# A change to a kernel

A Trainium2 kernel in raw Bass. Each change is traced through the code before it is run; then its result is given, and at the end why.

## The inputs

From the reference program:

~~~python
kernel_name = 'mk_conv_attn_hybrid_d2_conv_nchw768_r4_f5f95c'
~~~

The reference program's inputs, by name, type and shape:

~~~text
x: float32 [8, 192, 16, 16]
L0_conv_conv_w: float32 [192, 220]
L0_conv_conv_b: float32 [192]
L1_attn_wq: float32 [192, 192]
L1_attn_wk: float32 [192, 192]
L1_attn_wv: float32 [192, 192]
L1_ffn_Wg: float32 [8, 192]
L1_ffn_bg: float32 [8]
L1_ffn_W1: float32 [8, 469, 192]
L1_ffn_W2: float32 [8, 469, 192]
L1_ffn_W3: float32 [8, 192, 469]
~~~

## The kernel

This version passes the check below. Parts that the changes do not touch are left out, as marked.

~~~python
from contextlib import ExitStack
import concourse.bass as bass
from concourse import mybir
F32 = mybir.dt.float32
F32R = mybir.dt.float32r
BF16 = mybir.dt.bfloat16
I32 = mybir.dt.int32
U32 = mybir.dt.uint32
ALU = mybir.AluOpType
ACT = mybir.ActivationFunctionType
AX_X = mybir.AxisListType.X
P = 128
IMAGES = 8
SIDE = 16
PIX = SIDE * SIDE
C = 192
CA, CB = P, C - P
HALVES = PIX // P
TILES = IMAGES * HALVES
GROUPS = 32
KERNEL = 7
REACH = KERNEL // 2
NEAR = P + 4 * SIDE
EDGE = REACH * SIDE + REACH
REACHED = 2 * EDGE + 1
TAPS = REACHED + 1
GROW = NEAR + EDGE
SHEAR = GROW + 1
HALF_SPAN = P * SHEAR
IMAGE_SPAN = HALVES * HALF_SPAN
SKEW = P - (PIX - NEAR) - EDGE
LAG = 4
TOKEN_GANGS = ((0, 1), (1, 3), (3, 8))
GANGS = ((0, 2), (2, 5), (5, 8))
EXPERTS = 8
F = 469
FE = F + 1
FT = 4
W12 = 2 * FE
W3C = FT * C
STAGE = 2 * W12 + W3C
WALL = 3 * W12 + 2 * W3C
SLOTS = TILES + EXPERTS - 1
PAD = P
REGION = TILES * P + PAD
EMPTY = EXPERTS * REGION
NO_TOKEN = 1 << 20
ROW = C + 4
EPS_NORM = 1e-12
EPS = 1e-5
NEG = -1e30
SM_SCALE = float(C) ** -0.5
AHEAD = 2
S1 = {}
S2 = {}
_at = 0
for _n, _w in (("gm", 4 * CA), ("cf", 2 * C), ("taps", C), ("place", TAPS), ("beside", P), ("wq", 4 * CA), ("wk", 4 * CA), ("wv", 2 * C)):
    S1[_n] = (_at, _at + _w)
    _at += _w
# ... lines 60 to 62 left out
    S2[_n] = (_at, _at + _w)
    _at += _w
S2N = _at
def build(nc, x_cm, x_tm, small1, small2, w_all, out):
    xs = nc.dram_tensor("token_rows", (EMPTY + P, ROW), F32).ap()
    near = nc.dram_tensor("near_rows", (IMAGES * IMAGE_SPAN + HALF_SPAN,), F32).ap()
    top = ExitStack()
    with top:
        def sb(name, shape, dt=F32, ctx=top):
            return ctx.enter_context(nc.sbuf_tensor(name, shape, dt))
        def sem(name):
            return top.enter_context(nc.semaphore(name))
        bank = [top.enter_context(nc.psum_tensor(f"bank{i}", [P, 512], F32)) for i in range(8)]
        rows = sb("rows", [P, SLOTS, ROW])
        s2 = sb("small2_sb", [P, S2N])
        stage = sb("stage", [P, 2, STAGE])
        mH = sb("mH", [P, 4 * CA], F32R)
        mL = sb("mL", [P, 2 * CA], F32R)
        vwH = sb("vwH", [P, 2 * C], F32R)
        vwL = sb("vwL", [P, C], F32R)
        mBl = sb("mBl", [CB, 2 * CA], F32R)
        vwBl = sb("vwBl", [CB, C], F32R)
        tri_sb = sb("tri_sb", [P, 2 * P], BF16)
        eps_c = sb("eps_c", [P, 1])
        half_c = sb("half_c", [P, TILES])
        run = sb("run", [P, EXPERTS])
        wgc = sb("wgc", [P, 2 * EXPERTS])
        posi = sb("posi", [P, TILES], I32)
        def c2(name):
            return s2[:, S2[name][0]:S2[name][1]]
        ident = c2("id")
        unread = rows[:, TILES:SLOTS].rearrange("p j c -> p (j c)")
        sc_sb, Pr, PT = (unread[:, 3 * P * k:3 * P * (k + 1)] for k in range(3))
        early = ExitStack()
        early.enter_context(nc.sbuf_tensor("early_gap", [P, WALL], F32R))
        xcm = sb("xcm", [P, IMAGES, 2, PIX], ctx=early)
        s1 = sb("small1_sb", [P, S1N], ctx=early)
        f32t = sb("f32t", [P, 2, 2, PIX], ctx=early)
        diag = sb("diag", [P, LAG, HALVES, P], ctx=early)
        f2 = sb("f2", [P, LAG + 1, 2, 2, PIX], F32R, early)
        fQ = sb("fQ", [P, 2, PIX], F32R, early)
        spread = sb("spread", [P, 2, HALVES, P], ctx=early)
# ... lines 105 to 109 left out
        cfH = sb("cfH", [P, 2 * C], F32R, early)
        cfL = sb("cfL", [P, C], F32R, early)
        gst = sb("gst", [P, IMAGES, 2, 6], ctx=early)
        mq = sb("mq", [P, IMAGES, 2, 2, 2], ctx=early)
        msq = sb("msq", [P, IMAGES, 2, 2], ctx=early)
        mv = sb("mv", [P, IMAGES, 2, 2], ctx=early)
        gvar = sb("gvar", [P, IMAGES, 2], ctx=early)
        grs = sb("grs", [P, IMAGES, 2], ctx=early)
        gnb = sb("gnb", [P, IMAGES, 2], ctx=early)
        ssq = sb("ssq", [P, TILES], ctx=early)
        rn = sb("rn", [P, TILES], ctx=early)
        emptyt = sb("emptyt", [P, ROW], ctx=early)
        early.close()
        middle = ExitStack()
        middle.enter_context(nc.sbuf_tensor("middle_gap", [P, EXPERTS * WALL], F32R))
        xn = sb("xn", [P, HALVES, C], ctx=middle)
        XH = sb("XH", [P, 2, 2, PIX], F32R, middle)
        XL = sb("XL", [P, 2, PIX], F32R, middle)
        UH = sb("UH", [P, 2, 2, PIX], F32R, middle)
        uAl = sb("uAl", [P, 2, PIX], F32R, middle)
        uBl = sb("uBl", [CB, 2, PIX], F32R, middle)
        V = sb("V", [P, 2, HALVES, C], ctx=middle)
        x2T = sb("x2T", [P, 2, PIX], ctx=middle)
        tstat = sb("tstat", [P, TILES, 6], ctx=middle)
        ln1 = sb("ln1", [P, TILES, 2], ctx=middle)
        ln1v = sb("ln1v", [P, TILES], ctx=middle)
        ln2 = sb("ln2", [P, HALVES, 2], ctx=middle)
        lnv = sb("lnv", [P, HALVES], ctx=middle)
        rsum = sb("rsum", [P, 2], ctx=middle)
        nmx = sb("nmx", [P, 2], ctx=middle)
        ssum = sb("ssum", [P, 2], ctx=middle)
        lg = sb("lg", [P, 2, EXPERTS], ctx=middle)
        gmx = sb("gmx", [P, 2], ctx=middle)
        oh = sb("oh", [P, 2, EXPERTS], BF16, middle)
        pos = sb("pos", [P, 2], ctx=middle)
        middle.close()
        wall = sb("wall", [P, EXPERTS, WALL], F32R)
        xf = sb("xf", [P, 2 * CA])
        FH = sb("FH", [P, 2, 2, P], F32R)
        FL = sb("FL", [P, 2, 2, P], F32R)
        gh = sb("gh", [P, 2, FT * P])
        HH = sb("HH", [P, 2, FT, P], F32R)
        HL = sb("HL", [P, 2, FT, P], F32R)
# ... lines 153 to 161 left out
        def on(t, k):
            return not isinstance(t, int) or 0 <= t - k < IMAGES
        def c1(name):
            return s1[:, S1[name][0]:S1[name][1]]
        small1_in, ident_in, small2_in, tm_in = sem("small1_in"), sem("ident_in"), sem("small2_in"), sem("tm_in")
        cm_in = [sem(f"cm_in{g}") for g in range(len(GANGS))]
        stage_in = [sem("stage_in0"), sem("stage_in1")]
        empty_out = sem("empty_out")
        near_out = [sem("near_out0"), sem("near_out1")]
        taps_in = [sem("taps_in0"), sem("taps_in1")]
        dve = sem("dve_step")
        prep_ready, m_ready, m_split, wsplit_hi, small_split = sem("prep_ready"), sem("m_ready"), sem("m_split"), sem("wsplit_hi"), sem("small_split")
        gstat_in, gstat_ready, gvar_ready, gstd_ready, gnorm_ready = sem("gstat_in"), sem("gstat_ready"), sem("gvar_ready"), sem("gstd_ready"), sem("gnorm_ready")
        f_ready, fh_ready, fl_ready, fqh_ready, fql_ready = sem("f_ready"), sem("fh_ready"), sem("fl_ready"), sem("fqh_ready"), sem("fql_ready")
        conv_ready, conv_taken, gram_ready, gram_taken = sem("conv_ready"), sem("conv_taken"), sem("gram_ready"), sem("gram_taken")
        ssq_ready, ssq_kept, rn_ready, spread_ready, rnb_ready, rnb_copied = sem("ssq_ready"), sem("ssq_kept"), sem("rn_ready"), sem("spread_ready"), sem("rnb_ready"), sem("rnb_copied")
        taps_t_ready, taps_copied, wtap_ready, wtap_copied = sem("taps_t_ready"), sem("taps_copied"), sem("wtap_ready"), sem("wtap_copied")
        filled, empty_ready = sem("filled"), sem("empty_ready")
        (xn_ready, xt_ready, xh_ready, xl_ready, u_ready, uh_ready, ul_ready, v_ready, v_copied, s_ready, max_ready,
         exp_ready, pt_ready, pt_copied, o_ready, t2_ready, t2t_ready, x2_copied, g_ready, oh_ready, pf_ready,
         pos_ready, var_ready, rs_ready, ln_ready, ln1_ready, o_taken, dve2, wall_hi, wall_lo) = (sem(n) for n in (
             "xn_ready", "xt_ready", "xh_ready", "xl_ready", "u_ready", "uh_ready", "ul_ready", "v_ready", "v_copied",
             "s_ready", "max_ready", "exp_ready", "pt_ready", "pt_copied", "o_ready", "t2_ready", "t2t_ready",
             "x2_copied", "g_ready", "oh_ready", "pf_ready", "pos_ready", "var_ready", "rs_ready", "ln_ready", "ln1_ready", "o_taken", "dve2", "wall_hi", "wall_lo"))
        group_in, attn_in, attn_split = sem("group_in"), sem("attn_in"), sem("attn_split")
        ln1_sums, ln1_var, ln1_kept, ln1_root = sem("ln1_sums"), sem("ln1_var"), sem("ln1_kept"), sem("ln1_root")
        held, wall_q, wall_hi3 = sem("held"), sem("wall_q"), sem("wall_hi3")
        gate_sum, gate_ready = sem("gate_sum"), sem("gate_ready")
        scattered, table_ready = sem("scattered"), sem("table_ready")
        slot_in = [sem("slot_in0"), sem("slot_in1")]
        out_sent = [sem("out_sent0"), sem("out_sent1")]
        (fx_ready, fxt_ready, fh2_ready, fl2_ready, h1_ready, h_ready, silu_ready, gh_ready, gt_ready, hh_ready, hl_ready, y_ready,
         y_taken, yo_free, dve3) = (sem(n) for n in ("fx_ready", "fxt_ready", "fh2_ready", "fl2_ready", "h1_ready", "h_ready", "silu_ready", "gh_ready",
                                            "gt_ready", "hh_ready", "hl_ready", "y_ready", "y_taken", "yo_free", "dve3"))
        block = top.enter_context(nc.Block())
        @block.sync
        def _(sp):
            def load_images(g):
                a, z = GANGS[g]
                sp.dma_start(xcm[:, a:z].rearrange("p b t x -> p b (t x)"), x_cm[a:z].rearrange("b p x -> p b x")).then_inc(cm_in[g], 16)
            conv0, attn0 = S1["cf"][0], S1["wq"][0]
            load_images(0)
            sp.dma_start(s1[:, 0:conv0], small1[:, 0:conv0]).then_inc(group_in, 16)
            load_images(1)
            sp.dma_start(s1[:, attn0:S1N], small1[:, attn0:S1N]).then_inc(attn_in, 16)
            sp.dma_start(s2[:, 0:P], small2[:, 0:P]).then_inc(ident_in, 16)
            sp.dma_start(s1[:, conv0:attn0], small1[:, conv0:attn0]).then_inc(small1_in, 16)
            load_images(2)
            sp.dma_start(rows[:, 0:TILES, 0:C], x_tm).then_inc(tm_in, 16)
            sp.dma_start(s2[:, P:S2N], small2[:, P:S2N]).then_inc(small2_in, 16)
            def weights_in(e):
                sp.dma_start(stage[:, e % 2], w_all[e]).then_inc(stage_in[e % 2], 16)
            def gram_to(b):
                sp.wait_ge(gram_taken, b + 1)
                at = IMAGE_SPAN * b
                to = near[at:at + IMAGE_SPAN].rearrange("(h x) -> h x", h=HALVES)[:, 0:P * GROW].rearrange("h (p c) -> p h c", c=GROW)
                sp.dma_start(to, gram[:, b % 2]).then_inc(near_out[b % 2], 16)
            def taps_from(b):
                if b >= 2:
                    sp.wait_ge(taps_t_ready, b - 1)
                sp.wait_ge(near_out[b % 2], 16 * (b // 2 + 1))
                at = IMAGE_SPAN * b
                of = near[at:at + HALVES * (HALF_SPAN + SKEW)].rearrange("(h x) -> h x", h=HALVES)[:, 0:HALF_SPAN].rearrange("h (p c) -> p h c", c=SHEAR)
                sp.dma_start(taps[:, b % 2, :, 0:REACHED], of[:, :, 0:REACHED]).then_inc(taps_in[b % 2], 16)
# ... lines 226 to 241 left out
            def load_slot(j, par, k):
                if k is not None:
                    sp.wait_ge(slot_in[par], 16 * k)
                sp.wait_ge(table_ready, 1)
                off = sp.value_load(slot_row[0:1, bass.ds(j, 1)], min_val=0, max_val=EMPTY)
                sp.dma_start(rows[:, bass.ds(j, 1), :].rearrange("p a c -> p (a c)"), xs[bass.ds(off, P), :]).then_inc(slot_in[par], 16)
            for j in range(2):
                load_slot(j, j, None)
            with sp.Fori(1, SLOTS // 2) as i:
                for par in range(2):
                    load_slot(2 * i + par, par, i)
            load_slot(SLOTS - 1, (SLOTS - 1) % 2, (SLOTS - 1) // 2)
            for par in range(2):
                sp.wait_ge(out_sent[par], 16 * ((SLOTS + 1 - par) // 2))
        @block.gpsimd
        def _(pool):
            nc.gpsimd.memset(half_c[:], -0.5).then_inc(filled, 1)
            nc.gpsimd.memset(emptyt[:], 0.0).then_inc(filled, 1)
            nc.gpsimd.memset(gram[:].rearrange("p b h c -> p (b h c)"), 0.0).then_inc(filled, 1)
            nc.gpsimd.memset(taps[:].rearrange("p b h c -> p (b h c)"), 1.0).then_inc(filled, 1)
            pool.wait_ge(filled, 2)
            nc.gpsimd.iota(emptyt[:, C + 2:C + 3].bitcast(I32), pattern=[[0, 1]], base=NO_TOKEN, channel_multiplier=0).then_inc(empty_ready, 1)
            nc.gpsimd.iota(rows[:, 0:TILES, C + 2].bitcast(I32), pattern=[[P, TILES]], base=0, channel_multiplier=1).then_inc(filled, 1)
            nc.gpsimd.memset(rows[:, 0:TILES, C + 3], 0.0).then_inc(filled, 1)
            def group_root(g):
                a, z = GANGS[g]
                pool.wait_ge(gvar_ready, g + 1)
                r = grs[:, a:z].rearrange("p b t -> p (b t)")
                nc.gpsimd.tensor_tensor(r, gvar[:, a:z].rearrange("p b t -> p (b t)"), half_c[:, 0:2 * (z - a)], ALU.pow).then_inc(gstd_ready, 1)
                pool.wait_ge(gstd_ready, g + 1)
                nc.gpsimd.tensor_tensor(gnb[:, a:z], mv[:, a:z, :, 0], grs[:, a:z], ALU.mult).then_inc(gnorm_ready, 1)
            def pixel_root(b):
                at = slice(HALVES * b, HALVES * (b + 1))
                pool.wait_ge(ssq_kept, b + 1)
                nc.gpsimd.tensor_tensor(rn[:, at], ssq[:, at], half_c[:, 0:HALVES], ALU.pow).then_inc(rn_ready, 1)
            def spread_norms(b):
                pool.wait_ge(rn_ready, b + 1)
                if b >= 2:
                    pool.wait_ge(rnb_ready, b - 1)
                wide = [P, HALVES, P]
                nc.gpsimd.tensor_tensor(spread[:, b % 2], ident.rearrange("p (a q) -> p a q", a=1).to_broadcast(wide),
                                        rn[:, HALVES * b:HALVES * (b + 1)].rearrange("p (h a) -> p h a", a=1).to_broadcast(wide),
                                        ALU.mult).then_inc(spread_ready, 1)
            def token_factors(g):
                a, z = TOKEN_GANGS[g]
                lo, hi, n = HALVES * a, HALVES * z, g + 1
                pool.wait_ge(ln1_var, z)
                m, y = ln1[:, lo:hi, 0], ln1[:, lo:hi, 1]
                nc.gpsimd.tensor_scalar(m, m, -1.0, None, ALU.mult)
                nc.gpsimd.tensor_scalar(ln1v[:, lo:hi], y, EPS, None, ALU.add).then_inc(ln1_kept, 1)
                pool.wait_ge(ln1_kept, n)
                nc.gpsimd.tensor_tensor(y, ln1v[:, lo:hi], half_c[:, 0:hi - lo], ALU.pow).then_inc(ln1_root, 1)
                pool.wait_ge(ln1_root, n)
                nc.gpsimd.tensor_tensor(m, m, y, ALU.mult).then_inc(ln1_ready, 1)
            group_root(0)
            group_root(1)
# ... lines 298 to 310 left out
            def scatter_tokens(b):
                pool.wait_ge(pos_ready, b + 1 + AHEAD)
                pool.wait_ge(t2_ready, b + 1 + AHEAD)
                for h in range(HALVES):
                    j = 2 * b + h
                    pool.indirect_dma_start(out=xs, out_offset=bass.IndirectOffsetOnAxis(ap=posi[:, j:j + 1].bitcast(U32), axis=0),
                                            in_=rows[:, j], in_offset=None,
                                            bounds_check=EMPTY - 1, oob_is_err=False).then_inc(scattered, 16)
            def token_root(b):
                pool.wait_ge(var_ready, b + 1 + AHEAD)
                nc.gpsimd.tensor_scalar(lnv[:], ln2[:, :, 1], EPS, None, ALU.add).then_inc(ln_ready, 1)
                pool.wait_ge(ln_ready, b + 1)
                nc.gpsimd.tensor_tensor(ln2[:, :, 1], lnv[:], half_c[:, 0:HALVES], ALU.pow).then_inc(rs_ready, 1)
                pool.wait_ge(rs_ready, b + 1 + AHEAD)
                nc.gpsimd.tensor_copy(rows[:, HALVES * b:HALVES * (b + 1), C:C + 2], ln2[:]).then_inc(t2_ready, 1)
            def weights_lo(e):
                pool.wait_ge(wall_hi, e + 1)
                pool.wait_ge(tm_in, 16)
                w, raw = wall[:, e], stage[:, e % 2]
                nc.gpsimd.tensor_tensor(w[:, W12:2 * W12], raw[:, 0:W12], w[:, 0:W12].bitcast(F32), ALU.subtract)
                pool.wait_ge(wall_hi3, e + 1)
                w3 = w[:, 3 * W12:WALL].rearrange("p (k s c) -> p k s c", s=2, c=C)
                nc.gpsimd.tensor_tensor(w3[:, :, 1], raw[:, 2 * W12:STAGE].rearrange("p (k c) -> p k c", c=C),
                                        w3[:, :, 0].bitcast(F32), ALU.subtract).then_inc(wall_lo, 1)
            for s in (rs_ready, t2_ready):
                pool.sem_inc(s, AHEAD)
# ... lines 337 to 346 left out
            def send_slot(j, par):
                if j:
                    pool.wait_ge(out_sent[1 - par], 16 * ((j + 1) // 2))
                    pool.sem_inc(yo_free, 1)
                pool.wait_ge(y_taken, j + 1 + AHEAD)
                pool.wait_ge(tm_in, 16)
                pool.indirect_dma_start(out=out, out_offset=bass.IndirectOffsetOnAxis(ap=rows[:, j, C + 2:C + 3].bitcast(U32), axis=0),
                                        in_=yo[:, par], in_offset=None, bounds_check=TILES * P - 1, oob_is_err=False).then_inc(out_sent[par], 16)
# ... lines 355 to 357 left out
        def _(sc):
# ... lines 359 to 361 left out
            def norm_pixels(b):
                if b >= 2:
                    sc.wait_ge(fl_ready, b - 1)
                for t in range(2):
                    ins = nc.scalar.activation(f32t[:, b % 2, t], xcm[:, b, t], ACT.Identity, scale=grs[:, b, t:t + 1], bias=gnb[:, b, t:t + 1])
                ins.then_inc(f_ready, 1)
            def high_pixels(b):
                sc.wait_ge(f_ready, b + 1)
                if b > LAG:
                    sc.wait_ge(conv_ready, b - LAG)
                nc.scalar.activation(f2[:, b % (LAG + 1), :, 0], f32t[:, b % 2], ACT.Copy).then_inc(fh_ready, 1)
                if b >= 2:
                    sc.wait_ge(gram_ready, b - 1)
                nc.scalar.activation(fQ[0:CB, b % 2], f32t[0:CB, b % 2, 1], ACT.Copy).then_inc(fqh_ready, 1)
            def copy_norms(b):
                sc.wait_ge(rnb_ready, b + 1)
                if b >= 2:
                    sc.wait_ge(gram_taken, b - 1)
                nc.scalar.activation(rnb[:, b % 2], bank[2 - b % 2][:, 0:PIX], ACT.Copy).then_inc(rnb_copied, 1)
            def copy_taps(b):
                sc.wait_ge(taps_t_ready, b + 1)
                if b >= 2:
                    sc.wait_ge(conv_ready, b - 1)
                nc.scalar.activation(tapsT[:, b % 2], bank[5][0:TAPS, 0:PIX], ACT.Copy).then_inc(taps_copied, 1)
            def weights_hi(part, e):
                w, raw = wall[:, e], stage[:, e % 2]
                if part == 0:
                    if e > 0:
                        sc.wait_ge(conv_taken, IMAGES)
                    sc.wait_ge(stage_in[e % 2], 16 * (e // 2 + 1))
                    nc.scalar.activation(w[:, 0:W12], raw[:, 0:W12], ACT.Copy)
                elif part == 1:
                    nc.scalar.activation(w[:, 2 * W12:3 * W12], raw[:, W12:2 * W12], ACT.Copy).then_inc(wall_hi, 1)
                else:
                    w3 = w[:, 3 * W12:WALL].rearrange("p (k s c) -> p k s c", s=2, c=C)
                    nc.scalar.activation(w3[:, :, 0], raw[:, 2 * W12:STAGE].rearrange("p (k c) -> p k c", c=C), ACT.Copy).then_inc(wall_hi3, 1)
            def take_xt(t, par):
                sc.wait_ge(xt_ready, t + 1 + AHEAD)
                nc.scalar.activation(XH[:, par].rearrange("p t x -> p (t x)"), bank[0][:], ACT.Copy).then_inc(xh_ready, 1)
            def take_u(t, par):
                sc.wait_ge(u_ready, t + 1 + AHEAD)
                nc.scalar.activation(UH[:, par].rearrange("p t x -> p (t x)"), bank[1][:], ACT.Copy).then_inc(uh_ready, 1)
            def take_v(t, par):
                sc.wait_ge(v_ready, t + 1 + AHEAD)
                nc.scalar.activation(V[:, par].rearrange("p h c -> p (h c)"), bank[2][:, 0:HALVES * C], ACT.Copy).then_inc(v_copied, 1)
# ... lines 407 to 433 left out
            def norm_image(t):
                sc.wait_ge(xt_ready, t + 1 + AHEAD)
                sc.sem_inc(held, 1)
                for h in range(HALVES):
                    j = 2 * t + (2 + h)
                    src = rows[:, bass.ds(j, 1), 0:C].rearrange("p a c -> p (a c)")
                    nb, rs = (ln1[:, bass.ds(j, 1), k:k + 1].rearrange("p a k -> p (a k)") for k in range(2))
                    ins = nc.scalar.activation(xn[:, h], src, ACT.Identity, scale=rs, bias=nb)
                ins.then_inc(xn_ready, 1)
# ... lines 443 to 479 left out
            def ffn_step(j, par, back, mid, nxt):
                if back:
                    sc.wait_ge(gt_ready, j + AHEAD)
                    nc.scalar.activation(HH[:, 1 - par].rearrange("p k x -> p (k x)"), bank[5][:], ACT.Copy).then_inc(hh_ready, 1)
                if mid:
                    sc.wait_ge(h1_ready, j + 1 + AHEAD)
                    nc.scalar.activation(gh[:, par, 0:FE], bank[1 + 2 * par][:, 0:FE], ACT.Silu).then_inc(silu_ready, 1)
                if nxt:
                    sc.wait_ge(fxt_ready, j + 2 + AHEAD)
                    nc.scalar.activation(FH[:, 1 - par].rearrange("p t x -> p (t x)"), bank[0][:, 0:2 * P], ACT.Copy).then_inc(fh2_ready, 1)
            ffn_step(-1, 1, False, False, True)
            ffn_step(0, 0, False, True, True)
            ffn_step(1, 1, True, True, True)
            with sc.Fori(0, SLOTS // 4) as i:
                for u in range(4):
                    ffn_step(4 * i + (2 + u), u % 2, True, True, True)
            ffn_step(SLOTS - 1, 0, True, True, False)
            ffn_step(SLOTS, 1, True, False, False)
        @block.vector
        def _(ve):
            steps = [0]
            def link(ins):
                steps[0] += 1
                ins.then_inc(dve, 1)
                ve.wait_ge(dve, steps[0])
            nc.vector.memset(eps_c[:], EPS).then_inc(prep_ready, 1)
            for s in (var_ready, o_taken, xl_ready, max_ready, ul_ready, oh_ready, pos_ready):
                ve.sem_inc(s, AHEAD)
            def low_parts(hi, lo, raw, width):
                nc.vector.tensor_tensor(lo[:], raw[:, 0:width], hi[:, 0:width].bitcast(F32), ALU.subtract)
                return nc.vector.tensor_tensor(hi[CB:P, width:2 * width], raw[CB:P, width:2 * width],
                                               hi[CB:P, width:2 * width].bitcast(F32), ALU.subtract)
            def moments(g):
                a, z = GANGS[g]
                ve.wait_ge(cm_in[g], 16)
                for b in range(a, z):
                    for t in range(2):
                        ins = nc.vector.bn_stats(gst[:, b, t], xcm[:, b, t])
                link(ins)
                st = gst[:, a:z].rearrange("p b t (e k) -> p (b t) e k", k=3)
                m = mq[:, a:z].rearrange("p b t e k -> p (b t) e k")
                s = msq[:, a:z].rearrange("p b t e -> p (b t) e")
                nc.vector.tensor_scalar(m[:, :, :, 0], st[:, :, :, 1], -1.0, None, ALU.mult)
                link(nc.vector.tensor_tensor(s, st[:, :, :, 1], st[:, :, :, 1], ALU.mult))
                nc.vector.scalar_tensor_tensor(out=m[:, :, :, 1], in0=st[:, :, :, 2], scalar=2.0 / PIX, in1=s,
                                               op0=ALU.mult, op1=ALU.add).then_inc(gstat_in, 1)
            def group_factors(g):
                a, z = GANGS[g]
                n = z - a
                ve.wait_ge(gstat_ready, g + 1)
                for t in range(2):
                    c0 = 8 * a + 4 * n * t
                    ins = nc.vector.tensor_reduce(mv[:, a:z, t], bank[0][:, c0:c0 + 4 * n].rearrange("p (b e k) -> p b k e", e=2, k=2), AX_X, ALU.add)
                link(ins)
                link(nc.vector.tensor_tensor(gvar[:, a:z], mv[:, a:z, :, 0], mv[:, a:z, :, 0], ALU.mult))
                nc.vector.scalar_tensor_tensor(out=gvar[:, a:z], in0=mv[:, a:z, :, 1], scalar=EPS, in1=gvar[:, a:z],
                                               op0=ALU.add, op1=ALU.subtract).then_inc(gvar_ready, 1)
            def split_pixels(b):
                par = b % (LAG + 1)
                ve.wait_ge(fh_ready, b + 1)
                nc.vector.tensor_tensor(f2[:, par, :, 1], f32t[:, b % 2], f2[:, par, :, 0].bitcast(F32), ALU.subtract).then_inc(fl_ready, 1)
                if b >= 2:
                    ve.wait_ge(gram_ready, b - 1)
                ve.wait_ge(fl_ready, b + 1)
                nc.vector.tensor_copy(fQ[CB:P, b % 2], f2[CB:P, par, 1, 1].bitcast(F32)).then_inc(fql_ready, 1)
            def pixel_squares(b):
                ve.wait_ge(gram_ready, b + 1)
                ve.wait_ge(ident_in, 16)
                for h in range(HALVES):
                    c0 = NEAR * h + (NEAR - P) * h
                    ins = nc.vector.tensor_tensor_reduce(out=diag[:, b % LAG, h], in0=bank[3 + b % 2][:, c0:c0 + P], in1=ident, scale=1.0, scalar=0.0,
                                                         op0=ALU.mult, op1=ALU.add, accum_out=ssq[:, HALVES * b + h:HALVES * b + h + 1])
                ins.then_inc(ssq_ready, 1)
                ve.wait_ge(ssq_ready, b + 1)
                at = slice(HALVES * b, HALVES * (b + 1))
                nc.vector.tensor_scalar(ssq[:, at], ssq[:, at], EPS_NORM * EPS_NORM, None, ALU.max).then_inc(ssq_kept, 1)
            def take_gram(b):
                ve.wait_ge(rnb_copied, b + 1)
                ve.wait_ge(rn_ready, b + 1)
                ve.wait_ge(filled, 3)
                if b >= 2:
                    ve.wait_ge(near_out[b % 2], 16 * (b // 2))
                for h in range(HALVES):
                    c0, q0 = EDGE * (1 - h), (PIX - NEAR) * h
                    ins = nc.vector.scalar_tensor_tensor(out=gram[:, b % 2, h, c0:c0 + NEAR], in0=bank[3 + b % 2][:, NEAR * h:NEAR * (h + 1)],
                                                         scalar=rn[:, HALVES * b + h:HALVES * b + h + 1], in1=rnb[:, b % 2, q0:q0 + NEAR],
                                                         op0=ALU.mult, op1=ALU.mult)
                ins.then_inc(gram_taken, 1)
            def take_conv(b):
                ve.wait_ge(conv_ready, b + 1)
                ve.wait_ge(tm_in, 16)
                dst = rows[:, HALVES * b:HALVES * (b + 1), 0:C]
                nc.vector.tensor_tensor(dst, bank[6 + b % 2][:, 0:HALVES * C].rearrange("p (h c) -> p h c", c=C), dst, ALU.add).then_inc(conv_taken, 1)
            def token_stats(b):
                ve.wait_ge(conv_taken, b + 1)
                for j in range(HALVES * b, HALVES * (b + 1)):
                    ins = nc.vector.bn_stats(tstat[:, j], rows[:, j, 0:C])
                ins.then_inc(ln1_sums, 1)
                ve.wait_ge(ln1_sums, b + 1)
                for j in range(HALVES * b, HALVES * (b + 1)):
                    ins = nc.vector.bn_aggr(ln1[:, j], tstat[:, j])
                ins.then_inc(ln1_var, 1)
            LINKS = 14
            def hold():
                ve.sem_inc(held, 1)
            def low_xt(t, par):
                ve.wait_ge(xh_ready, t + 1 + AHEAD)
                nc.vector.tensor_tensor(XL[:, par], bank[0][:, 0:PIX], XH[:, par, 0].bitcast(F32), ALU.subtract)
                nc.vector.tensor_tensor(XH[CB:P, par, 1], bank[0][0:CB, PIX:2 * PIX], XH[0:CB, par, 1].bitcast(F32), ALU.subtract).then_inc(xl_ready, 1)
            def low_u(t, par):
                ve.wait_ge(uh_ready, t + 1 + AHEAD)
                nc.vector.tensor_tensor(uAl[:, par], bank[1][:, 0:PIX], UH[:, par, 0].bitcast(F32), ALU.subtract)
                nc.vector.tensor_tensor(uBl[:, par], bank[1][0:CB, PIX:2 * PIX], UH[0:CB, par, 1].bitcast(F32), ALU.subtract).then_inc(ul_ready, 1)
            def leftover(e):
                ve.wait_ge(wall_hi, e + 1)
                w = wall[CB:P, e, 2 * W12:3 * W12]
                nc.vector.tensor_tensor(w, stage[CB:P, e % 2, W12:2 * W12], w.bitcast(F32), ALU.subtract).then_inc(wall_q, 1)
            def step(t, par):
                done = [0]
                def link(ins):
                    done[0] += 1
                    ins.then_inc(dve2, 1)
                    ve.wait_ge(dve2, LINKS * t + done[0])
                wide = [P, HALVES, EXPERTS]
                if on(t, 2):
                    ve.wait_ge(o_ready, t - 1 + AHEAD)
                    link(nc.vector.reciprocal(rsum[:], ssum[:]))
                if on(t, 0):
                    low_xt(t, par)
                if on(t, 1):
                    ve.wait_ge(s_ready, t + AHEAD)
                    hold()
                    nc.vector.tensor_tensor_reduce(out=sc_sb[:, 0:P], in0=bank[3][:, 0:P], in1=c2("mask")[:, 0:P], scale=-SM_SCALE, scalar=-NEG,
# ... lines 613 to 664 left out
            for i in range(IMAGES + LAG):
                if i < IMAGES:
                    split_pixels(i)
                if i == 0:
                    group_factors(1)
                if 1 <= i <= IMAGES:
                    pixel_squares(i - 1)
                if 2 <= i < IMAGES + 2:
                    take_gram(i - 2)
                if i == 1:
                    moments(2)
                if i == 2:
                    group_factors(2)
                if i == LAG - 1:
                    ve.wait_ge(small1_in, 16)
                    ve.wait_ge(wsplit_hi, 1)
                    low_parts(cfH, cfL, c1("cf"), C).then_inc(small_split, 1)
                if i == LAG:
                    ve.wait_ge(m_split, 2)
                    for hi, lo, lo_b, raw, width in ((vwH, vwL, vwBl, c1("wv"), C), (mH, mL, mBl, bank[7], 2 * CA)):
                        nc.vector.tensor_tensor(lo[:], raw[:, 0:width], hi[:, 0:width].bitcast(F32), ALU.subtract)
                        ins = nc.vector.tensor_tensor(lo_b[:], raw[0:CB, width:2 * width], hi[0:CB, width:2 * width].bitcast(F32), ALU.subtract)
                    ins.then_inc(attn_split, 1)
                if i > LAG:
                    take_conv(i - LAG - 1)
                if i == LAG + 1:
                    ve.wait_ge(small2_in, 16)
                    nc.vector.tensor_copy(tri_sb[:], c2("tri"))
                    nc.vector.tensor_copy(run[:], c2("base"))
                    nc.vector.memset(wgc[0:CB, EXPERTS:2 * EXPERTS], 0.0)
                if i == LAG + 2:
                    ve.wait_ge(gate_sum, 1)
                    for rows_of, at in ((slice(0, P), 0), (slice(CB, P), EXPERTS)):
                        ins = nc.vector.scalar_tensor_tensor(out=wgc[rows_of, at:at + EXPERTS], in0=bank[0][rows_of, 0:EXPERTS], scalar=-1.0 / C,
                                                             in1=c2("wg")[rows_of, at:at + EXPERTS], op0=ALU.mult, op1=ALU.add)
                    ins.then_inc(gate_ready, 1)
                if i == IMAGES - 2:
                    token_stats(0)
                if i == IMAGES:
                    token_stats(1)
                if i == IMAGES + 1:
                    low_xt(0, 0)
# ... lines 707 to 720 left out
            ve.wait_ge(pos_ready, IMAGES + AHEAD)
            link(nc.vector.scalar_tensor_tensor(out=tiles_i[:], in0=run[:], scalar=float(P - 1), in1=c2("base"), op0=ALU.add, op1=ALU.subtract))
            link(nc.vector.tensor_scalar(tiles_i[:], tiles_i[:], P.bit_length() - 1, None, ALU.logical_shift_right))
            nc.vector.tensor_copy(tiles_f[:], tiles_i[:])
# ... lines 725 to 729 left out
            starts = ends[:, 0]
            link(nc.vector.tensor_tensor(starts, ends[:, 1], tiles_f[:], ALU.subtract))
            wide = [P, SLOTS, EXPERTS]
            slot = c2("slot")[:, 0:SLOTS]
            slot3 = slot.rearrange("p (j a) -> p j a", a=1).to_broadcast(wide)
            def over_slots(v):
                return v.rearrange("p (a e) -> p a e", a=1).to_broadcast(wide)
# ... lines 737 to 749 left out
            def norm_slot(j, par, loaded):
                ve.wait_ge(slot_in[par], 16 * loaded)
                ve.wait_ge(fxt_ready, j + AHEAD)
                row = rows[:, bass.ds(j, 1), :].rearrange("p a c -> p (a c)")
                mean, rs = row[:, C:C + 1], row[:, C + 1:C + 2]
                nc.vector.tensor_scalar(xf[:, 0:C], row[:, 0:C], mean, rs, ALU.subtract, ALU.mult)
                nc.vector.tensor_scalar(xf[:, C:2 * CA], row[:, CA:C], mean, rs, ALU.subtract, ALU.mult).then_inc(fx_ready, 1)
            def ffn_step(j, par, back, mid, nxt, after=None):
                if back:
                    ve.wait_ge(hh_ready, j + AHEAD)
                    nc.vector.tensor_tensor(HL[:, 1 - par].rearrange("p k x -> p (k x)"), bank[5][:],
                                            HH[:, 1 - par].rearrange("p k x -> p (k x)").bitcast(F32), ALU.subtract).then_inc(hl_ready, 1)
                if mid:
                    ve.wait_ge(h_ready, j + 1 + AHEAD)
                    ve.wait_ge(silu_ready, j + 1 + AHEAD)
                    nc.vector.tensor_tensor(gh[:, par, 0:FE], gh[:, par, 0:FE], bank[2 + 2 * par][:, 0:FE], ALU.mult).then_inc(gh_ready, 1)
                if nxt:
                    ve.wait_ge(fh2_ready, j + 2 + AHEAD)
                    nc.vector.tensor_tensor(FL[:, 1 - par].rearrange("p t x -> p (t x)"), bank[0][:, 0:2 * P],
                                            FH[:, 1 - par].rearrange("p t x -> p (t x)").bitcast(F32), ALU.subtract).then_inc(fl2_ready, 1)
                if after is not None:
                    norm_slot(j + 2, par, after)
# ... lines 772 to 791 left out
        def _(pe):
# ... lines 793 to 795 left out
            def group_sums(g):
                a, z = GANGS[g]
                n = z - a
                pe.wait_ge(gstat_in, g + 1)
                for m in range(2):
                    c0 = 8 * a + 4 * n * m
                    for t in range(2):
                        mm = nc.tensor.matmul(bank[0][:, c0:c0 + 4 * n], gm[:, t, CA * m:CA * (m + 1)],
                                              mq[:, a:z, t, :, :].rearrange("p b e k -> p b (e k)"), start=(t == 0), stop=(t == 1))
                mm.then_inc(gstat_ready, 1)
            def products(dst, xh_a, xl_a, xh_b, xl_b, y_a, yl_a, y_q, more=False):
                nc.tensor.matmul(dst, xh_a, y_a, start=True, stop=False)
                nc.tensor.matmul(dst, xh_a, yl_a, start=False, stop=False)
                nc.tensor.matmul(dst, xl_a, y_a, start=False, stop=False)
                nc.tensor.matmul(dst, xh_b, y_q, start=False, stop=False)
                return nc.tensor.matmul(dst, xl_b, y_q, start=False, stop=not more)
            def near_norms(b):
                pe.wait_ge(spread_ready, b + 1)
                if b >= 2:
                    pe.wait_ge(rnb_copied, b - 1)
                nc.tensor.matmul(bank[2 - b % 2][:, 0:PIX], c1("beside"), spread[:, b % 2].rearrange("p h q -> p (h q)"), start=True, stop=True).then_inc(rnb_ready, 1)
            def turn_taps(b):
                pe.wait_ge(taps_in[b % 2], 16 * (b // 2 + 1))
                pe.wait_ge(filled, 4)
                if b:
                    pe.wait_ge(taps_copied, b)
                for h in range(HALVES):
                    mm = nc.tensor.transpose(bank[5][0:TAPS, P * h:P * (h + 1)], taps[:, b % 2, h], ident)
                mm.then_inc(taps_t_ready, 1)
# ... lines 825 to 838 left out
            def conv_taps(b):
                pe.wait_ge(taps_copied, b + 1)
                for h in range(HALVES):
                    mm = nc.tensor.matmul(bank[6 + b % 2][:, C * h:C * (h + 1)], tapsT[:, b % 2, P * h:P * (h + 1)], wtap[:], start=False, stop=(h == HALVES - 1))
                mm.then_inc(conv_ready, 1)
# ... lines 844 to 848 left out
                par = b % (LAG + 1)
                for h in range(HALVES):
                    q, p = slice(P * h, P * (h + 1)), slice((PIX - NEAR) * h, (PIX - NEAR) * h + NEAR)
                    dst = bank[3 + b % 2][:, NEAR * h:NEAR * (h + 1)]
                    nc.tensor.matmul(dst, f2[:, par, 0, 0, q], f2[:, par, 0, 0, p], start=True, stop=False)
                    nc.tensor.matmul(dst, f2[:, par, 0, 0, q], f2[:, par, 0, 1, p], start=False, stop=False)
                    nc.tensor.matmul(dst, f2[:, par, 0, 1, q], f2[:, par, 0, 0, p], start=False, stop=False)
                    nc.tensor.matmul(dst, fQ[:, b % 2, q], f2[:, par, 1, 0, p], start=False, stop=False)
                    mm = nc.tensor.matmul(dst, fQ[:, b % 2, q], f2[:, par, 1, 1, p], start=False, stop=True)
                mm.then_inc(gram_ready, 1)
            def scores(t, old):
                pe.wait_ge(ul_ready, t + AHEAD)
                pe.wait_ge(max_ready, t - 1 + AHEAD)
                for h in range(HALVES):
                    q, k = slice(P * h, P * (h + 1)), slice(0, P * (h + 1))
                    dst = bank[3][:, P * h:P * h + P * (h + 1)]
                    nc.tensor.matmul(dst, UH[:, old, 0, q], XH[:, old, 0, k], start=True, stop=False)
                    nc.tensor.matmul(dst, UH[:, old, 0, q], XL[:, old, k], start=False, stop=False)
                    nc.tensor.matmul(dst, uAl[:, old, q], XH[:, old, 0, k], start=False, stop=False)
                    nc.tensor.matmul(dst, UH[:, old, 1, q], XH[:, old, 1, k], start=False, stop=False)
                    mm = nc.tensor.matmul(dst, uBl[:, old, q], XH[0:CB, old, 1, k], start=False, stop=True)
                mm.then_inc(s_ready, 1)
            def project(t, par):
                pe.wait_ge(xl_ready, t + 1 + AHEAD)
                pe.wait_ge(ul_ready, t + AHEAD)
                for m in range(2):
                    dst = bank[1][:, PIX * m:PIX * (m + 1)]
                    c = slice(CA * m, CA * (m + 1))
                    q = slice(2 * CA + CA * m, 2 * CA + CA * (m + 1))
                    nc.tensor.matmul(dst, mH[:, c], XH[:, par, 0], start=True, stop=False)
                    nc.tensor.matmul(dst, mH[:, c], XL[:, par], start=False, stop=False)
                    nc.tensor.matmul(dst, mL[:, c], XH[:, par, 0], start=False, stop=False)
                    nc.tensor.matmul(dst, mH[:, q], XH[:, par, 1], start=False, stop=False)
                    mm = nc.tensor.matmul(dst, mBl[:, c], XH[0:CB, par, 1], start=False, stop=True)
                mm.then_inc(u_ready, 1)
            def values(t, par):
                pe.wait_ge(v_copied, t + AHEAD)
                for h in range(HALVES):
                    q = slice(P * h, P * (h + 1))
                    dst = bank[2][:, C * h:C * (h + 1)]
                    nc.tensor.matmul(dst, XH[:, par, 0, q], vwH[:, 0:C], start=True, stop=False)
                    nc.tensor.matmul(dst, XH[:, par, 0, q], vwL[:], start=False, stop=False)
                    nc.tensor.matmul(dst, XL[:, par, q], vwH[:, 0:C], start=False, stop=False)
                    nc.tensor.matmul(dst, XH[:, par, 1, q], vwH[:, C:2 * C], start=False, stop=False)
                    mm = nc.tensor.matmul(dst, XH[0:CB, par, 1, q], vwBl[:], start=False, stop=True)
                mm.then_inc(v_ready, 1)
            def turn_image(t):
                pe.wait_ge(xn_ready, t + 2 + AHEAD)
                pe.wait_ge(xl_ready, t + 1 + AHEAD)
                for h in range(HALVES):
                    nc.tensor.transpose(bank[0][:, P * h:P * (h + 1)], xn[:, h, 0:CA], ident)
                    mm = nc.tensor.transpose(bank[0][0:CB, PIX + P * h:PIX + P * (h + 1)], xn[:, h, CA:C], ident)
                mm.then_inc(xt_ready, 1)
            def turn_rows(t):
                pe.wait_ge(o_taken, t - 1 + AHEAD)
                pe.wait_ge(x2_copied, t - 2 + AHEAD)
                for part in range(2):
                    for h in range(HALVES):
                        at = PIX * part + P * h
                        mm = nc.tensor.transpose(bank[6][:, at:at + P], rows[:, 2 * t + (h - 4), CB * part:CB * part + P], ident)
                mm.then_inc(t2t_ready, 1)
            def step(t, par):
                old = 1 - par
                if on(t, 1) and not (isinstance(t, int) and t == 1):
                    scores(t, old)
                if on(t, 3):
                    pe.wait_ge(x2_copied, t - 2 + AHEAD)
# ... lines 916 to 931 left out
                if on(t, 1):
                    pe.wait_ge(pt_copied, t + AHEAD)
                    pe.wait_ge(v_copied, t + AHEAD)
                    pe.wait_ge(o_taken, t - 1 + AHEAD)
                    nc.tensor.matmul(bank[5][:, 0:C], PT[:, 0:P], V[:, old, 0], start=True, stop=True)
                    nc.tensor.matmul(bank[5][:, C:2 * C], PT[:, P:2 * P], V[:, old, 0], start=True, stop=False)
                    nc.tensor.matmul(bank[5][:, C:2 * C], PT[:, 2 * P:3 * P], V[:, old, 1], start=False, stop=True).then_inc(o_ready, 1)
                if on(t, 2) and t > IMAGES:
                    turn_rows(t)
# ... lines 941 to 955 left out
            pe.wait_ge(group_in, 16)
            group_sums(0)
            group_sums(1)
            pe.wait_ge(small1_in, 16)
            nc.tensor.matmul(bank[5][0:TAPS, 0:C], c1("place"), c1("taps"), start=True, stop=True).then_inc(wtap_ready, 1)
            for i in range(1, IMAGES + LAG):
                if i <= IMAGES:
                    near_gram(i - 1)
                if i == 1:
                    pe.wait_ge(attn_in, 16)
                    wq, wk = (c1(n).rearrange("p (t n) -> p t n", t=2) for n in ("wq", "wk"))
                    for m in range(2):
                        for t in range(2):
                            mm = nc.tensor.matmul(bank[7][:, 2 * CA * m:2 * CA * (m + 1)], wq[:, t, CA * m:CA * (m + 1)], wk[:, t, :], start=(t == 0), stop=(t == 1))
                    mm.then_inc(m_ready, 1)
                if i == 2:
                    group_sums(2)
                if 2 <= i < IMAGES + 2:
                    near_norms(i - 2)
                if i == IMAGES + 2:
                    project(0, 0)
                    values(0, 0)
                if i == IMAGES + 3:
                    turn_image(0)
                    scores(1, 0)
                if i >= LAG:
                    if i == LAG:
                        pe.wait_ge(ident_in, 16)
                        pe.wait_ge(small_split, 1)
                        pe.wait_ge(wtap_copied, 1)
                    turn_taps(i - LAG)
                    conv(i - LAG)
                    conv_taps(i - LAG)
                if i == LAG + 2:
                    pe.wait_ge(small2_in, 16)
                    pe.wait_ge(gvar_ready, len(GANGS))
                    nc.tensor.matmul(bank[0][:, PIX:PIX + P], ident, ident, start=True, stop=True)
                    nc.tensor.matmul(bank[0][:, PIX + P:2 * PIX], ident, ident, start=True, stop=True)
                    wg, ones = c2("wg"), c2("tri")[:, P:2 * P]
                    nc.tensor.matmul(bank[0][:, 0:EXPERTS], ones, wg[:, 0:EXPERTS], start=True, stop=False)
                    nc.tensor.matmul(bank[0][:, 0:EXPERTS], ones, wg[:, EXPERTS:2 * EXPERTS], start=False, stop=True).then_inc(gate_sum, 1)
                if i == IMAGES:
                    pe.wait_ge(gate_ready, 1)
                    turn_image(-1)
            for t in range(1, IMAGES + 3):
# ... lines 1001 to 1005 left out
            def ffn_step(j, par, back, mid, nxt, w_back=None):
                def expert(j):
                    pe.wait_ge(table_ready, 1)
                    e = pe.value_load(slot_expert[0:1, bass.ds(j, 1)], min_val=0, max_val=EXPERTS - 1)
                    def cols(p0, p1, c0, c1):
                        return wall[p0:p1, bass.ds(e, 1), c0:c1].rearrange("p a c -> p (a c)")
                    return cols
# ... lines 1013 to 1029 left out
                if nxt:
                    pe.wait_ge(fx_ready, j + 2 + AHEAD)
                    pe.wait_ge(fl2_ready, j + 1 + AHEAD)
                    for part in range(2):
                        mm = nc.tensor.transpose(bank[0][:, P * part:P * (part + 1)], xf[:, CA * part:CA * (part + 1)], ident)
                    mm.then_inc(fxt_ready, 1)
                if back:
# ... lines 1037 to 1056 left out
def lay_out(x, conv_w, conv_b, wq, wk, wv, Wg, bg, W1, W2, W3):
    import numpy as np
    f = np.float32
    def a_bb(m):
        return np.stack([m[:CA], np.concatenate([m[CA:], m[CA:]])], 1)
    def a_b0(m):
        return np.stack([m[:CA], np.concatenate([m[CA:], np.zeros_like(m[CA:])])], 1)
    def a_0b(m):
        return np.stack([m[:CA], np.concatenate([np.zeros_like(m[CA:]), m[CA:]])], 1)
    def cols_a_bb(m):
        return np.concatenate([m[:, :CA], m[:, CA:], m[:, CA:]], 1)
    xt = x.reshape(IMAGES, C, PIX)
    x_cm = np.stack([xt[:, :CA], np.concatenate([xt[:, CA:], xt[:, CA:]], 1)], 2).reshape(IMAGES, P, 2 * PIX)
    x_tm = xt.transpose(0, 2, 1).reshape(TILES, P, C).transpose(1, 0, 2)
    group = np.arange(C) // (C // GROUPS)
# ... lines 1072 to 1102 left out
    w3 = w3.reshape(EXPERTS, FT, P, C).transpose(0, 2, 1, 3).reshape(EXPERTS, P, W3C)
    w_all = np.concatenate([w12[:, :CA], np.concatenate([w12[:, CA:], w12[:, CA:]], 1), w3], 2)
    return [("x_cm", x_cm), ("x_tm", x_tm), ("small1", small1), ("small2", small2), ("w_all", w_all)]
def kernel(x, L0_conv_conv_w, L0_conv_conv_b, L1_attn_wq, L1_attn_wk, L1_attn_wv, L1_ffn_Wg, L1_ffn_bg, L1_ffn_W1, L1_ffn_W2, L1_ffn_W3):
# ... lines 1107 to 1109 left out
    ins = lay_out(*(np.asarray(a) for a in (x, L0_conv_conv_w, L0_conv_conv_b, L1_attn_wq, L1_attn_wk, L1_attn_wv,
                                            L1_ffn_Wg, L1_ffn_bg, L1_ffn_W1, L1_ffn_W2, L1_ffn_W3)))
    nc = bacc.Bacc("TRN2", target_bir_lowering=False, num_devices=1)
    arrays, args = {}, []
    for name, a in ins:
        arrays["in_" + name] = np.ascontiguousarray(a)
        args.append(nc.dram_tensor("in_" + name, a.shape, mybir.dt.from_np(a.dtype), kind="ExternalInput").ap())
    out = nc.dram_tensor("out_rows", (TILES * P, C), F32, kind="ExternalOutput").ap()
# ... lines 1118 to 1122 left out
~~~

## The check

Each version is built for the chip and then run in the instruction-level simulator with its race detector on. The run must end, and the outputs must be finite and agree with the reference within bounds. A version can fail by a data race, a semaphore race, a deadlock, NaN or inf, wrong values, a read of memory that it has not written, or a refusal by the build. The simulator fills memory that was never written with NaN and refuses most reads of bytes that still belong to an earlier tile. The race detector takes semaphore waits and drains, with what follows from them, as order. Queue order serves between TensorE's matmuls and transposes, except in the row-tile case below; on another engine it does not order a compute instruction's write after an earlier compute instruction's read, whatever the distance. It also counts as data races, when nothing orders them, two engines on one PSUM bank and 32-partition quadrant, reads included; two matmuls from different row tiles of one tiling mode into one bank and quadrant; and two Pool instructions in which different Q7 cores both read or both write the same 16 partitions, the cores being counted from each operand's start partition. A wait on an engine's compute instruction covers its earlier compute instructions. Most reads of SBUF or PSUM bytes last written under another tensor's name are refused, padding included.

## Change 1, to the kernel above

~~~diff
--- before.py
+++ after.py
@@ -80,8 +80,8 @@
         mL = sb("mL", [P, 2 * CA], F32R)
         vwH = sb("vwH", [P, 2 * C], F32R)
         vwL = sb("vwL", [P, C], F32R)
-        mBl = sb("mBl", [CB, 2 * CA], F32R)
-        vwBl = sb("vwBl", [CB, C], F32R)
+        mBl = sb("mBl", [P, 2 * CA], F32R)
+        vwBl = sb("vwBl", [P, C], F32R)
         tri_sb = sb("tri_sb", [P, 2 * P], BF16)
         eps_c = sb("eps_c", [P, 1])
         half_c = sb("half_c", [P, TILES])
@@ -127,7 +127,7 @@
         XL = sb("XL", [P, 2, PIX], F32R, middle)
         UH = sb("UH", [P, 2, 2, PIX], F32R, middle)
         uAl = sb("uAl", [P, 2, PIX], F32R, middle)
-        uBl = sb("uBl", [CB, 2, PIX], F32R, middle)
+        uBl = sb("uBl", [P, 2, PIX], F32R, middle)
         V = sb("V", [P, 2, HALVES, C], ctx=middle)
         x2T = sb("x2T", [P, 2, PIX], ctx=middle)
         tstat = sb("tstat", [P, TILES, 6], ctx=middle)
@@ -186,7 +186,7 @@
         group_in, attn_in, attn_split = sem("group_in"), sem("attn_in"), sem("attn_split")
         ln1_sums, ln1_var, ln1_kept, ln1_root = sem("ln1_sums"), sem("ln1_var"), sem("ln1_kept"), sem("ln1_root")
         held, wall_q, wall_hi3 = sem("held"), sem("wall_q"), sem("wall_hi3")
-        gate_sum, gate_ready = sem("gate_sum"), sem("gate_ready")
+        gate_sum, gate_ready, zeroed = sem("gate_sum"), sem("gate_ready"), sem("zeroed")
         scattered, table_ready = sem("scattered"), sem("table_ready")
         slot_in = [sem("slot_in0"), sem("slot_in1")]
         out_sent = [sem("out_sent0"), sem("out_sent1")]
@@ -503,6 +503,9 @@
                 ins.then_inc(dve, 1)
                 ve.wait_ge(dve, steps[0])
             nc.vector.memset(eps_c[:], EPS).then_inc(prep_ready, 1)
+            nc.vector.memset(mBl[CB:P, :].bitcast(F32), 0.0).then_inc(zeroed, 1)
+            nc.vector.memset(vwBl[CB:P, :].bitcast(F32), 0.0).then_inc(zeroed, 1)
+            nc.vector.memset(uBl[CB:P, :].rearrange("p b x -> p (b x)").bitcast(F32), 0.0).then_inc(zeroed, 1)
             for s in (var_ready, o_taken, xl_ready, max_ready, ul_ready, oh_ready, pos_ready):
                 ve.sem_inc(s, AHEAD)
             def low_parts(hi, lo, raw, width):
@@ -589,7 +592,7 @@
             def low_u(t, par):
                 ve.wait_ge(uh_ready, t + 1 + AHEAD)
                 nc.vector.tensor_tensor(uAl[:, par], bank[1][:, 0:PIX], UH[:, par, 0].bitcast(F32), ALU.subtract)
-                nc.vector.tensor_tensor(uBl[:, par], bank[1][0:CB, PIX:2 * PIX], UH[0:CB, par, 1].bitcast(F32), ALU.subtract).then_inc(ul_ready, 1)
+                nc.vector.tensor_tensor(uBl[0:CB, par], bank[1][0:CB, PIX:2 * PIX], UH[0:CB, par, 1].bitcast(F32), ALU.subtract).then_inc(ul_ready, 1)
             def leftover(e):
                 ve.wait_ge(wall_hi, e + 1)
                 w = wall[CB:P, e, 2 * W12:3 * W12]
@@ -683,7 +686,7 @@
                     ve.wait_ge(m_split, 2)
                     for hi, lo, lo_b, raw, width in ((vwH, vwL, vwBl, c1("wv"), C), (mH, mL, mBl, bank[7], 2 * CA)):
                         nc.vector.tensor_tensor(lo[:], raw[:, 0:width], hi[:, 0:width].bitcast(F32), ALU.subtract)
-                        ins = nc.vector.tensor_tensor(lo_b[:], raw[0:CB, width:2 * width], hi[0:CB, width:2 * width].bitcast(F32), ALU.subtract)
+                        ins = nc.vector.tensor_tensor(lo_b[0:CB, :], raw[0:CB, width:2 * width], hi[0:CB, width:2 * width].bitcast(F32), ALU.subtract)
                     ins.then_inc(attn_split, 1)
                 if i > LAG:
                     take_conv(i - LAG - 1)
@@ -866,7 +869,7 @@
                     nc.tensor.matmul(dst, UH[:, old, 0, q], XL[:, old, k], start=False, stop=False)
                     nc.tensor.matmul(dst, uAl[:, old, q], XH[:, old, 0, k], start=False, stop=False)
                     nc.tensor.matmul(dst, UH[:, old, 1, q], XH[:, old, 1, k], start=False, stop=False)
-                    mm = nc.tensor.matmul(dst, uBl[:, old, q], XH[0:CB, old, 1, k], start=False, stop=True)
+                    mm = nc.tensor.matmul(dst, uBl[:, old, q], XH[:, old, 1, k], start=False, stop=True)
                 mm.then_inc(s_ready, 1)
             def project(t, par):
                 pe.wait_ge(xl_ready, t + 1 + AHEAD)
@@ -879,7 +882,7 @@
                     nc.tensor.matmul(dst, mH[:, c], XL[:, par], start=False, stop=False)
                     nc.tensor.matmul(dst, mL[:, c], XH[:, par, 0], start=False, stop=False)
                     nc.tensor.matmul(dst, mH[:, q], XH[:, par, 1], start=False, stop=False)
-                    mm = nc.tensor.matmul(dst, mBl[:, c], XH[0:CB, par, 1], start=False, stop=True)
+                    mm = nc.tensor.matmul(dst, mBl[:, c], XH[:, par, 1], start=False, stop=True)
                 mm.then_inc(u_ready, 1)
             def values(t, par):
                 pe.wait_ge(v_copied, t + AHEAD)
@@ -890,7 +893,7 @@
                     nc.tensor.matmul(dst, XH[:, par, 0, q], vwL[:], start=False, stop=False)
                     nc.tensor.matmul(dst, XL[:, par, q], vwH[:, 0:C], start=False, stop=False)
                     nc.tensor.matmul(dst, XH[:, par, 1, q], vwH[:, C:2 * C], start=False, stop=False)
-                    mm = nc.tensor.matmul(dst, XH[0:CB, par, 1, q], vwBl[:], start=False, stop=True)
+                    mm = nc.tensor.matmul(dst, XH[:, par, 1, q], vwBl[:], start=False, stop=True)
                 mm.then_inc(v_ready, 1)
             def turn_image(t):
                 pe.wait_ge(xn_ready, t + 2 + AHEAD)
@@ -973,6 +976,7 @@
                 if 2 <= i < IMAGES + 2:
                     near_norms(i - 2)
                 if i == IMAGES + 2:
+                    pe.wait_ge(zeroed, 3)
                     project(0, 0)
                     values(0, 0)
                 if i == IMAGES + 3:
~~~

### Trace

1. The hunks in order.
 - `mBl` and `vwBl` go from CB = 64 to P = 128 partitions, with free sizes 256 and 192 unchanged.
 - `uBl` goes from 64 to 128 partitions, free 2 × 256.
 - A semaphore `zeroed` is added.
 - Three VectorE memsets write zero to partitions 64..127 of `mBl`, `vwBl` and `uBl`, each incrementing `zeroed` by 1.
 - `low_u` and the `lo_b` write are narrowed to `0:CB`.
 - The last matmul in each of `scores`, `project` and `values` contracts over 128 partitions instead of 64 (banks 3, 1 and 2).
 - TensorE waits `zeroed >= 3` before `project(0, 0)`.

2. Space and addresses. The Bass rule is that a tensor with fewer than 128 partitions still reserves its bytes on all of them. `mBl` stays 1024 bytes per partition, `vwBl` 768, `uBl` 2048. No later tensor moves, so nothing new is asked of the space.

3. Do the early memsets of `uBl` hit a live early tensor? `uBl` belongs to `middle`, and early tensors are live when the memset runs. WALL = 3·940 + 2·768 = 4356 words = 17424 bytes. Early tensors start just past base + 17424, and middle ones at base + 8·17424 = base + 139392. The printed early tensors are:
 - `xcm` 16384, `s1` 2728 words = 10912, `f32t` 4096, `diag` 4096, `f2` 20480, `fQ` 2048, `spread` 2048, `cfH` 1536, `cfL` 768;
 - the small statistics and `emptyt`, about 2 KB.

 That is near 64 KB. Lines 105 to 109 are left out; the shapes used for `gram`, `rnb`, `taps`, `tapsT` and `wtap` suggest about 10 KB more. The end is near base + 92 KB, well below base + 139 KB. The memset does not touch early data.

4. Does any other name write `uBl`'s upper half before its last read? Within `middle`, `xn` takes 1536, `XH` 4096, `XL` 2048, `UH` 4096 and `uAl` 2048, so `uBl` lies at 13824..15872 past the end of `wall`. The late tensors after `wall` are `xf` 0..1024, `FH` to 3072, `FL` to 5120, `gh` to 9216, `HH` to 13312 and `HL` 13312..17408. Only `HL` covers `uBl`. An early pad fill of `gh`, if an unseen line has one, would land at 5120..9216 and miss it. `wall` ends exactly where `middle` begins, so the e = 0 weights do not reach it either.

5. Is the first `HL` write after the last read of `uBl`? The VectorE `ffn_step` waits `hh_ready` before writing `HL`. ScalarE posts `hh_ready` after `gt_ready`, which TensorE gives in the expert phase, after its last `scores`. A wait on a TensorE instruction covers the earlier ones, so the newly read partitions 64..127 are ordered as well.

6. Who writes the new stationary and moving halves before the first read? `mBl[CB:P]`, `vwBl[CB:P]` and `uBl[CB:P]` are written only by the memsets, whole rows: 256, 192 and 512 columns. The later writes are `lo_b[0:CB, :]` and `uBl[0:CB, par]`, on partitions 0..63, so the zeros survive all trips and both parities. On VectorE the memsets and the later writes touch disjoint partitions and need no wait between them.

7. Does `zeroed` count rightly? Three memsets give 1, 2, 3 once, and the sole wait asks for 3. No other increment or clear is printed. The memsets sit after only the `eps_c` memset and before any VectorE wait, so TensorE cannot hang at i = 10. `project(0, 0)` and `values(0, 0)` follow that wait at i = 10, `scores(1, 0)` at i = 11, and `for t in range(1, IMAGES + 3)` later still. No printed read precedes the wait.

8. Values: zero times what? The moving or stationary partner is now `XH[:, par, 1]` on all partitions. `take_xt` copies all of `bank[0]`, then `low_xt` writes the leftover to `XH[CB:P, par, 1]` and posts `xl_ready`. Is that half finite? It holds `bank[0][0:CB] - XH[0:CB]`, both written by transposes. The copy beforehand also reads `bank[0][CB:P, PIX:]`, which the two `ident, ident` matmuls at i = 6 fill on the same queue before `turn_image(-1)`. The extra 64 products are therefore exact zeros, and the sum equals the old K = 64 sum.

9. Is the `XH` upper half ordered for TensorE? `project` waits `xl_ready` at t + 1, and its fourth matmul already reads `XH[:, par, 1]` whole. `values(0, 0)` follows `project(0, 0)` on one queue. `scores(t, old)` waits `ul_ready`, posted by `low_u`, which follows the chain `uh_ready`, `u_ready`, `project`. The reuse of `XH` by a later trip is guarded for reads by other matmuls of the same groups, and the changed matmul still carries `u_ready`, `v_ready` or `s_ready`. The order of calls inside the `step` bodies is partly left out, but no wait was removed.

10. Operand legality. The contraction sides agree: 128 against 128 in all three matmuls. Output shapes are unchanged: `scores` writes P by 128 or 256 columns, `project` 256, `values` 192, each inside a 512-word bank. The flags `start=False, stop=True` are kept. The rows start at partition 0 and now span the whole array, as in the four matmuls before, so no smaller row tile joins the group. The memsets start at partition 64, on a quadrant boundary, into SBUF. `low_u`'s second write takes one PSUM input and one SBUF input, both from partition 0, as earlier.

11. Could the float32 memset into float32r tensors be refused? `.bitcast(F32)` makes the write plain float32, while every other printed write to such tensors is declared F32R. Zero is the same bit pattern after any rounding, so the value is safe. The Trainium skill does not say that a float32r matmul operand must come from a float32r write, so this remains the open risk with the builder.

12. PSUM and VectorE timing. The memsets touch no PSUM and use no second input, so no bank pairing or cross-quadrant input pair arises.

13. Weighing. No race, hang, NaN or stale read follows from the printed lines. The riskiest new access is TensorE's read of `uBl[CB:P]`. It is closed by `pe.wait_ge(zeroed, 3)`, by the address sum that keeps early tensors away, and by the `hh_ready` order that keeps `HL` away until later. The residual doubt is the dtype of the memsets at build time. The forecast is a pass.

Verdict before the run: it passes the check (chance of passing: 70 in 100).

### Result

The version passed the check. It also gave the right result on a Trainium2 chip.

## Why change 1 passed

A near version failed with a data race:

~~~text
RaceCondition: Serialization hazard (Pool instruction with Q7 core 4 writing SBUF partitions 64-79 then Pool instruction with Q7 core 0 writing SBUF partitions 64-79): the earlier instruction is Pool instruction #12 and engine Pool is only synchronized with Pool instructions through #6 when the current instruction issues; two Q7 cores both reading, or both writing, the same 16 SBUF partitions at the same time can corrupt data and hang the Pool engine (seen on trn2 hardware). Make the Pool engine wait for the earlier instruction's completion before it issues the current one.
Earlier instruction:
[cut]
~~~

From that version to this one:

~~~diff
--- before.py
+++ after.py
@@ -264,7 +264,4 @@
             nc.gpsimd.iota(rows[:, 0:TILES, C + 2].bitcast(I32), pattern=[[P, TILES]], base=0, channel_multiplier=1).then_inc(filled, 1)
             nc.gpsimd.memset(rows[:, 0:TILES, C + 3], 0.0).then_inc(filled, 1)
-            nc.gpsimd.memset(mBl[CB:P, :].bitcast(F32), 0.0).then_inc(zeroed, 1)
-            nc.gpsimd.memset(vwBl[CB:P, :].bitcast(F32), 0.0).then_inc(zeroed, 1)
-            nc.gpsimd.memset(uBl[CB:P, :].rearrange("p b x -> p (b x)").bitcast(F32), 0.0).then_inc(zeroed, 1)
             def group_root(g):
                 a, z = GANGS[g]
@@ -507,4 +504,7 @@
                 ve.wait_ge(dve, steps[0])
             nc.vector.memset(eps_c[:], EPS).then_inc(prep_ready, 1)
+            nc.vector.memset(mBl[CB:P, :].bitcast(F32), 0.0).then_inc(zeroed, 1)
+            nc.vector.memset(vwBl[CB:P, :].bitcast(F32), 0.0).then_inc(zeroed, 1)
+            nc.vector.memset(uBl[CB:P, :].rearrange("p b x -> p (b x)").bitcast(F32), 0.0).then_inc(zeroed, 1)
             for s in (var_ready, o_taken, xl_ready, max_ready, ul_ready, oh_ready, pos_ready):
                 ve.sem_inc(s, AHEAD)
~~~

The easiest place to break was the choice of engine for the three fills of `[CB:P]`. In the near version they were `nc.gpsimd.memset(...)`, placed after Pool memsets and iotas on all 128 partitions, such as `nc.gpsimd.memset(rows[:, 0:TILES, C + 3], 0.0)`.

In a Pool instruction the Q7 cores are counted from the operand's start partition. With start 0, core 4 writes partitions 64-79; with start 64, core 0 writes them. Queue order does not hold one core for another, and no printed wait stood directly before the moved fills. The message names that pattern: "Q7 core 4 writing SBUF partitions 64-79 then Pool instruction with Q7 core 0 writing SBUF partitions 64-79", with Pool synchronized only through #6 while the earlier one is #12. Likely #12 is one of those full-width fills and the later one the `mBl` memset; the message is cut, so the pair is not certain. The rule is in the check's text and the message.

As `nc.vector.memset` the fills use no Q7 cores. What remains is ordinary: `pe.wait_ge(zeroed, 3)` puts all three before `project(0, 0)`, and later VectorE writes to these three tensors reach only `0:CB`, so the zeros stay. Their partners in `XH[CB:P, par, 1]` are finite, so the extra products are zero.

The trace in hindsight. The forecast was right. Steps 6, 7 and 8 decided it: the fills cover 256, 192 and 512 columns, later writes stay on partitions 0..63, three increments meet a wait for 3, and zero times a finite leftover adds nothing.

One remark in step 8 is false: it says that `bank[0][0:CB]` and `XH[0:CB]` are both written by transposes, but only the bank is; `XH` is written by ScalarE's copy of the bank in `take_xt`. The values are finite all the same, so the conclusion stands. The sums recount: WALL is 4356 words or 17424 bytes, the middle region starts at 139392, `uBl` sits at 13824..15872 within it, and `HL` at 13312..17408.

The rough total in step 3 rests partly on left-out lines, and step 5 on the unseen TensorE expert code. The result settles step 11: the builder accepts the float32 fill of a float32r tensor. The trace did not say why the fills belong on VectorE rather than Pool, which is the point the near version shows.

To carry over. When a fill of partitions 64..127 is added, check which engine issues it: on Pool, after an instruction that starts at partition 0 and writes those partitions too, different Q7 cores can write the same 16 partitions at the same time unless a wait for that earlier instruction or an explicit drain stands between; on VectorE only the ordinary orderings need checking.
